# Two message-passing graph layers over 12500 nodes and 200000 edges

A Trainium2 kernel in raw Bass, and a series of changes to it. Each change is traced through the code, then its result is given.

Five engine queues run side by side and are ordered only by explicit semaphores; those in `from_one` start at one, so `done(n)` is n + 1. A sweep covers 196 edge chunks as 24 octets and a last group of four. The sync engine loads indices and features, gpsimd gathers source rows, the tensor engine forms products, window sums and projections, the scalar engine copies sums out of PSUM, and the vector engine mixes messages and adds each 112-node window into `acc`. Nodes are updated in 25 blocks of 500. When `early` is set, octet p of the scalar, vector and tensor engines also handles block p - 1, their last group handles block 23 and a closing loop handles block 24; the sync engine stores block p - 2 in octet p and blocks 22 to 24 in its closing loop. Otherwise the closing loops handle all 25.

## The inputs

The reference program's inputs, by name, type and shape:

~~~text
x: float32 [12500, 128]
src: int32 [200000]
dst: int32 [200000]
edge_attr_16: float32 [200000, 16]
edge_attr_6: float32 [200000, 6]
L0_gnn_W_rbf: float32 [128, 6]
L0_gnn_W1: float32 [128, 128]
L0_gnn_b1: float32 [128]
L0_gnn_W2: float32 [128, 128]
L0_gnn_b2: float32 [128]
L1_gnn_W1: float32 [272, 128]
L1_gnn_b1: float32 [128]
L1_gnn_W2: float32 [128, 128]
L1_gnn_b2: float32 [128]
L1_gnn_W3: float32 [256, 128]
L1_gnn_b3: float32 [128]
L1_gnn_W4: float32 [128, 128]
L1_gnn_b4: float32 [128]
~~~

## The kernel

This version passes the check below. Parts that the changes do not touch are left out, as marked.

~~~python
from contextlib import ExitStack
import numpy as np
import concourse.bass as bass
from concourse import mybir
F32 = mybir.dt.float32
BF16 = mybir.dt.bfloat16
I32 = mybir.dt.int32
ALU = mybir.AluOpType
ACT = mybir.ActivationFunctionType
AX_X = mybir.AxisListType.X
N_NODES, N_EDGES, HID = 12500, 200000, 128
N_RBF, N_EF = 6, 16
LN_EPS = 1e-5
RSQRT_SEED, NEWTON = 0x5F3759DF, 3
P = 128
ROWS = 125
NODE_TILES = N_NODES // ROWS
BT = 4
SPLIT = ROWS // 16 * 16
BN = BT * ROWS
BLOCKS = NODE_TILES // BT
PIECES = 5
PIECE_TILES = NODE_TILES // PIECES
PIECE_BLOCKS = BLOCKS // PIECES
POOL_TILES, DVE_TILES = BT, 2 * BT
K = 8
CHUNK = K * P
FULL = N_EDGES // CHUNK
TAIL = N_EDGES - FULL * CHUNK
TAIL_K = 4
TAIL_ROWS = TAIL // TAIL_K
N_CHUNKS = FULL + 1
RING = 4
GROUPS = N_CHUNKS // RING
OCTET = 2 * RING
OCTETS = GROUPS // 2
LEAD = 2
LAST_LEAD = 2
LEFT = BLOCKS - (OCTETS - 1)
WINDOW = P - N_EF
MIN_P = FULL // 3
assert OCTETS * 2 + 1 == GROUPS and LEFT == 2
assert TAIL_K * TAIL_ROWS == TAIL and GROUPS * RING == N_CHUNKS and MIN_P * 3 == FULL
def gnn_kernel(nc, x, dst, ids, ids_tail, rbf, rbf_tail, ef, ef_tail, w_rbf_t, w1_t, b1, w2_t, b2,
               m1, mb1, m2, mb2, m3, mb3, m4, mb4, out):
    h_table = nc.dram_tensor("h_table", (N_NODES, HID), F32).ap()
    a_table = nc.dram_tensor("a_table", (N_NODES, HID), F32).ap()
    b_table = nc.dram_tensor("b_table", (N_NODES + WINDOW, HID), F32).ap()
    lo_table = nc.dram_tensor("lo_table", (1, N_CHUNKS), F32).ap()
    hi_table = nc.dram_tensor("hi_table", (1, N_CHUNKS), F32).ap()
    with ExitStack() as ctx:
        def sb(name, shape, dt=F32):
            return ctx.enter_context(nc.sbuf_tensor(name, shape, dt))
        def sem(name):
            return ctx.enter_context(nc.semaphore(name))
        def sems(name, n):
            return [sem(f"{name}{i}") for i in range(n)]
        acc = sb("acc", [P, N_NODES + WINDOW])
        node_x = sb("node_x", [ROWS, NODE_TILES * HID])
        node_h = sb("node_h", [P, NODE_TILES * HID])
        gath = sb("gath", [P, RING, K, HID])
        lhs = sb("lhs", [P, RING, CHUNK])
# ... lines 63 to 77 left out
        span_i = sb("span_i", [1, 1], I32)
        start_node = sb("start_node", [1, OCTET * (OCTETS + 1)])
        slack = sb("slack", [1, N_CHUNKS])
        slack_min = sb("slack_min", [1, 1])
        span_slack = sb("span_slack", [1, 1])
        early_i = sb("early_i", [1, 1], I32)
        sums = sb("sums", [P, WINDOW])
        sums2 = sb("sums2", [P, WINDOW])
        deg = sb("deg", [1, WINDOW])
        ident = sb("ident", [P, P])
        ident_h = sb("ident_h", [P, P], BF16)
        ones_h = sb("ones_h", [P, 1], BF16)
        stats = sb("stats", [ROWS, PIECE_TILES, 6])
        half_sum = sb("half_sum", [ROWS, PIECE_TILES])
        diff = sb("diff", [ROWS, PIECE_TILES])
        squares = sb("squares", [ROWS, PIECE_TILES])
        neg_mean = sb("neg_mean", [ROWS, PIECE_TILES])
        var_eps = sb("var_eps", [ROWS, PIECE_TILES])
        newton = sb("newton", [ROWS, PIECE_TILES])
        seed = sb("seed", [ROWS, PIECE_TILES], I32)
        rstd = sb("rstd", [ROWS, NODE_TILES])
        nmr = sb("nmr", [ROWS, NODE_TILES])
# ... lines 100 to 107 left out
        m4_s = sb("m4_s", [P, HID])
        b1_s = sb("b1_s", [P, 1])
        mb3_s = sb("mb3_s", [P, 1])
        b2_s = sb("b2_s", [ROWS, HID])
# ... lines 112 to 114 left out
        psum = ctx.enter_context(nc.psum_tensor("psum", [P, 8, 512], F32))
# ... lines 116 to 118 left out
        lflat = lhs[:, :, :].rearrange("p r e -> p (r e)")
        u_buf = node_h[:, 0:BN]
        ht_buf = node_h[:, 512:512 + BN]
        h_buf = node_h[0:ROWS, 1024:1536]
        a_stage = node_h[0:ROWS, 1536:2048]
        b_stage = node_h[0:ROWS, 2048:2560]
        zeros = onehot[:, :, :, :].rearrange("p a k w -> p (a k w)")[0:WINDOW, 0:HID]
        ps_pre = psum[:, 0:2, :].rearrange("p a (k f) -> p (a k) f", f=HID)
# ... lines 127 to 134 left out
        ps_a, ps_b = psum[0:ROWS, 6, :], psum[0:ROWS, 7, :]
        ps_w4 = psum[0:ROWS, 6, :]
        def node_tiles(ap, j0, n):
            return ap[0:ROWS, bass.ds(j0 * HID, n * HID)]
        def table_rows(t, j0, n):
            return t[bass.ds(j0 * ROWS, n * ROWS), :].rearrange("(j p) f -> p j f", p=ROWS)
        waited = {name: sem(f"waited_{name}") for name in ("dve", "pool", "sp", "act")}
        x_loaded = sems("x_loaded", PIECES)
        dst_loaded = sem("dst_loaded")
        weights_loaded = sem("weights_loaded")
        extremes_ready = sem("extremes_ready")
        extremes_stored = sem("extremes_stored")
        extremes_loaded = sem("extremes_loaded")
# ... lines 148 to 161 left out
        dve_h_ready = sem("dve_h_ready")
        h_stored = sem("h_stored")
        bias_added = sem("bias_added")
        summed = sems("summed", 2)
# ... lines 166 to 205 left out
        N_WEIGHTS = 15 + RING
        H_STORES = 32 * (PIECES + 2)
# ... lines 208 to 210 left out
        def act_blocks_done(n):
            return min(PIECE_BLOCKS * (n + 1), DVE_J0 // BT)
        from_one = [*mixed, *acc_added, *sums_copied, turned_copied, w2_done, x2_ready, ht_copied,
                    xh_ready, b_ready, c_ready, a_stored, b_stored, w4_done, y_ready]
        def done(n):
            return n + 1
        def sweeps(eng):
            eng.wait_ge(span_ready, 2)
            widest = eng.value_load(span_i[0:1, 0:1], min_val=0, max_val=N_NODES - 1)
            return widest // WINDOW + 1
        def steer(eng):
            return eng.value_load(early_i[0:1, 0:1], min_val=0, max_val=1)
        def shape_of(i, r):
            return (TAIL_K, TAIL_ROWS) if i is LAST and r == RING - 1 else (K, P)
        LAST = "last"
        def number(i):
            return GROUPS - 1 if i is LAST else i
        def following(i, r):
            if r + 1 < RING:
                return i, r + 1
            return None if i is LAST else (i + 1, 0)
        def gathered_count(i, r):
            return 16 * K * number(i) + 16 * shape_of(i, r)[0]
        block = ctx.enter_context(nc.Block())
        @block.sync
        def _(sp):
            def load_nodes(tile, table, j0, n, done):
                dram = table_rows(table, j0, n)
                on_chip = tile.rearrange("p (j f) -> p j f", f=HID)
                for lo, hi in ((0, SPLIT), (SPLIT, ROWS)):
                    sp.dma_start(on_chip[lo:hi], dram[lo:hi]).then_inc(done, 16)
            def store_nodes(table, j0, n, tile, done):
                dram = table_rows(table, j0, n)
                on_chip = tile.rearrange("p (j f) -> p j f", f=HID)
                for lo, hi in ((0, SPLIT), (SPLIT, ROWS)):
                    sp.dma_start(dram[lo:hi], on_chip[lo:hi]).then_inc(done, 16)
            for n in range(PIECES):
                if n == 1:
                    sp.dma_start(dst3, dst[0:FULL * CHUNK].rearrange("(p k e) -> p k e", k=3, e=CHUNK)
                                 ).then_inc(dst_loaded, 16)
                    sp.dma_start(dst_t, dst[FULL * CHUNK:N_EDGES].rearrange("(a e) -> a e", a=1)
                                 ).then_inc(dst_loaded, 16)
                load_nodes(node_tiles(node_x, n * PIECE_TILES, PIECE_TILES), x, n * PIECE_TILES, PIECE_TILES,
                           x_loaded[n])
            for tile, src in ((w_rbf_s[:, :], w_rbf_t), (w1_s[:, :], w1_t), (w2_s[:, :], w2_t),
                              (m1a_s[:, :], m1[0:HID, :]), (m1b_s[:, :], m1[HID:2 * HID, :]),
                              (m2_s[:, :], m2), (m3a_s[:, :], m3[0:HID, :]), (m3b_s[:, :], m3[HID:2 * HID, :]),
                              (m4_s[:, :], m4), (b1_s[:, :], b1), (mb3_s[:, :], mb3), (mb2_s[:, :], mb2),
                              (b2_s[:, :], b2.partition_broadcast(ROWS)), (mb1_s[:, :], mb1.partition_broadcast(ROWS)),
                              (mb4_s[:, :], mb4.partition_broadcast(ROWS))):
                sp.dma_start(tile, src).then_inc(weights_loaded, 16)
            for r in range(RING):
                sp.dma_start(win_b[WINDOW:P, r, :], m1[2 * HID:2 * HID + N_EF, :]).then_inc(weights_loaded, 16)
# ... lines 264 to 269 left out
            sp.dma_start(chunk_lo[:, :], lo_table.partition_broadcast(P)).then_inc(extremes_loaded, 16)
            sp.dma_start(hi_row[:, :], hi_table).then_inc(extremes_loaded, 16)
            sp.wait_ge(zeros_ready, 1)
            sp.dma_start(b_table[N_NODES:N_NODES + WINDOW, :], zeros).then_inc(zeros_stored, 16)
            for n in range(PIECES - 1):
                sp.wait_ge(h_ready, act_blocks_done(n))
                store_nodes(h_table, n * PIECE_TILES, PIECE_TILES, node_tiles(node_h, n * PIECE_TILES, PIECE_TILES),
                            h_stored)
            for ready, count, j0, n in ((dve_h_ready, 1, DVE_J0, DVE_TILES),
                                        (h_ready, act_blocks_done(PIECES - 1), ACT_J0, DVE_J0 - ACT_J0),
                                        (pool_h_ready, 1, POOL_J0, POOL_TILES)):
                sp.wait_ge(ready, count)
                store_nodes(h_table, j0, n, node_tiles(node_h, j0, n), h_stored)
            n_sweeps = sweeps(sp)
            early = steer(sp)
            def load_chunk(layer, q, i, r):
                k, rows = shape_of(i, r)
                c = RING * number(i) + r
                sp.wait_ge(summed[layer], q * N_CHUNKS + c + 1)
                tail = k != K
                ids_src = ids_tail if tail else ids[bass.ds(c * P, P), :]
                sp.dma_start(idst[0:rows, r, 0:2 * k], ids_src).then_inc(ids_loaded[layer][r], 16)
                if layer == 0:
                    src = rbf_tail if tail else rbf[bass.ds(c * N_RBF, N_RBF), :]
                    sp.dma_start(lhs[0:N_RBF, r, 0:k * rows], src).then_inc(feats_loaded[0][r], 16)
                else:
                    src = ef_tail if tail else ef[bass.ds(c * N_EF, N_EF), :]
                    sp.dma_start(lhs[WINDOW:P, r, 0:k * rows], src).then_inc(feats_loaded[1][r], 16)
                    sp.wait_ge(b_stored, done(32 * BLOCKS))
                    base = sp.value_load(base_i[0:1, bass.ds(c, 1)], min_val=0, max_val=N_NODES)
                    sp.dma_start(win_b[0:WINDOW, r, :], b_table[bass.ds(base, WINDOW), :]
                                 ).then_inc(feats_loaded[1][r], 16)
            def store_ab(j):
                sp.wait_ge(a_ready, j + 1)
                store_nodes(a_table, j * BT, BT, a_stage, a_stored)
                sp.wait_ge(b_ready, done(j + 1))
                store_nodes(b_table, j * BT, BT, b_stage, b_stored)
            def store_out(j):
                sp.wait_ge(y_ready, done(j + 1))
                store_nodes(out, j * BT, BT, node_tiles(node_x, j * BT, BT), out_stored)
            def edge_sweeps(layer, store_block):
                with sp.Fori(0, n_sweeps) as q:
                    sp.wait_ge(window_ready[layer], q + 1)
                    sp.sem_inc(waited["sp"], 1)
                    for s in range(2 * OCTET):
                        load_chunk(layer, q, s // RING, s % RING)
                    with sp.Fori(2, OCTETS) as p:
                        for s in range(OCTET):
                            load_chunk(layer, q, 2 * p + s // RING, s % RING)
                            if s == RING:
                                with sp.If(early > 0):
                                    store_block(p - 2)
                    for r in range(RING):
                        load_chunk(layer, q, LAST, r)
                with sp.Fori(early * (BLOCKS - LEFT - 1), BLOCKS) as j:
                    store_block(j)
            edge_sweeps(0, store_ab)
            sp.wait_ge(zeros_stored, 16)
            edge_sweeps(1, store_out)
            sp.wait_ge(out_stored, 32 * BLOCKS)
            sp.wait_ge(h_stored, H_STORES)
            sp.wait_ge(weights_loaded, 16 * N_WEIGHTS)
        @block.gpsimd
        def _(pool):
            nc.gpsimd.iota(iota_w[:, :], pattern=[[1, WINDOW]], base=0, channel_multiplier=0,
                           allow_small_or_imprecise_dtypes=True).then_inc(consts_ready, 1)
            nc.gpsimd.iota(start_node[:, :].rearrange("p (a b) -> p a b", b=OCTET),
                           pattern=[[BN, OCTETS + 1], [0, OCTET]], base=0, channel_multiplier=0,
                           allow_small_or_imprecise_dtypes=True).then_inc(consts_ready, 1)
            nc.gpsimd.memset(ones_h[:, :], 1.0).then_inc(consts_ready, 1)
            nc.gpsimd.memset(ident[:, :], 0.0).then_inc(ident_zero, 1)
            nc.gpsimd.memset(ident_h[:, :], 0.0).then_inc(ident_zero, 1)
            nc.gpsimd.memset(zeros, 0.0).then_inc(zeros_ready, 1)
            pool.wait_ge(ident_zero, 2)
            nc.gpsimd.affine_select(out=ident[:, :], in_=ident[:, :], compare_op=ALU.not_equal, fill=1.0,
                                    base=0, pattern=[[-1, P]], channel_multiplier=1).then_inc(ident_ready, 1)
            nc.gpsimd.affine_select(out=ident_h[:, :], in_=ident_h[:, :], compare_op=ALU.not_equal, fill=1.0,
                                    base=0, pattern=[[-1, P]], channel_multiplier=1).then_inc(ident_ready, 1)
            nc.gpsimd.memset(acc[:, :], 0.0).then_inc(acc_zeroed, 1)
            pool.wait_ge(norm_ready, PIECES)
            for j in range(POOL_J0, NODE_TILES):
                nc.gpsimd.tensor_scalar(node_h[0:ROWS, j * HID:(j + 1) * HID], node_x[:, j * HID:(j + 1) * HID],
                                        rstd[:, j:j + 1], nmr[:, j:j + 1], ALU.mult, ALU.add
                                        ).then_inc(pool_h_step, 1)
            pool.wait_ge(pool_h_step, POOL_TILES)
            hv = node_tiles(node_h, POOL_J0, POOL_TILES)
            nc.gpsimd.tensor_scalar(hv, hv, 0.0, None, ALU.max).then_inc(pool_h_ready, 1)
            n_sweeps = sweeps(pool)
            def gather_group(layer, table, q, i):
                for r in range(RING):
                    k, rows = shape_of(i, r)
                    pool.wait_ge(ids_loaded[layer][r], 16 * (q * GROUPS + number(i) + 1))
                    pool.sem_inc(waited["pool"], 1)
                    for t in range(k):
                        pool.indirect_dma_start(
                            out=gath[0:rows, r, t, :], out_offset=None, in_=table,
                            in_offset=bass.IndirectOffsetOnAxis(ap=idst[0:rows, r, t:t + 1], axis=0),
                        ).then_inc(gathered[layer][r], 16)
            def edge_sweeps(layer, table):
                pool.sem_inc(counted_anew[layer], 1)
                with pool.Fori(0, n_sweeps) as q:
                    with pool.Fori(0, GROUPS - 1) as i:
                        gather_group(layer, table, q, i)
                    gather_group(layer, table, q, LAST)
                    for r in range(RING):
                        pool.wait_ge(gathered[layer][r], gathered_count(LAST, r))
                    pool.wait_ge(mixed[layer], done((q + 1) * N_CHUNKS))
                    pool.sem_inc(waited["pool"], 1)
                    nc.gpsimd.inc_swdge_sem(gathered[layer], [gathered_count(LAST, r) for r in range(RING)],
                                            mode="sub")
                    pool.sem_inc(counted_anew[layer], 1)
            pool.wait_ge(h_stored, H_STORES)
            edge_sweeps(0, h_table)
            pool.wait_ge(a_stored, done(32 * BLOCKS))
            edge_sweeps(1, a_table)
        @block.scalar
        def _(act):
            for s in from_one:
                act.sem_inc(s, 1)
            def normalise(j):
                for t in range(BT):
                    col = bass.ds(j * BT + t, 1)
                    last = nc.scalar.activation(node_tiles(node_h, j * BT + t, 1), node_tiles(node_x, j * BT + t, 1),
                                                ACT.Relu, bias=nmr[:, col], scale=rstd[:, col])
                last.then_inc(h_ready, 1)
            for n in range(PIECES):
                act.wait_ge(norm_ready, n + 1)
                normalise(n * PIECE_BLOCKS)
                with act.Fori(n * PIECE_BLOCKS + 1, act_blocks_done(n)) as j:
                    normalise(j)
            n_sweeps = sweeps(act)
            early = steer(act)
            def copy_sums(layer, g):
                act.wait_ge(summed[layer], RING + g + 1)
                if layer == 1:
                    nc.scalar.copy(deg[:, :], ps_deg)
                nc.scalar.copy(sums[:, :], ps_sum).then_inc(sums_copied[layer], 1)
            def silu_block(j, layer, bias):
                act.wait_ge(w4_done if layer else w2_done, done(j))
                act.sem_inc(waited["act"], 1)
                nc.scalar.activation(u_buf, acc[:, bass.ds(j * BN, BN)], ACT.Silu, **bias
                                     ).then_inc(v_ready if layer else u_ready, 1)
            def normalise2(j):
                act.wait_ge(norm2_ready, j + 1)
                act.wait_ge(xh_ready, done(j))
                act.sem_inc(waited["act"], 1)
                for t in range(BT):
                    last = nc.scalar.activation(h_buf[:, t * HID:(t + 1) * HID], node_tiles(node_x, j * BT + t, 1),
                                                ACT.Relu, bias=nmr[:, t:t + 1], scale=rstd[:, t:t + 1])
                last.then_inc(h2_ready, 1)
            def copy_ht(j):
                act.wait_ge(ht_ready, j + 1)
                nc.scalar.copy(ht_buf, ps_t).then_inc(ht_copied, 1)
            def keep_c(j):
                act.wait_ge(c_done, j + 1)
                act.sem_inc(waited["act"], 1)
                nc.scalar.activation(acc[:, bass.ds(j * BN, BN)], ps_c, ACT.Identity, bias=mb3_s[:, 0:1]
                                     ).then_inc(c_ready, 1)
            def block_part0(s, j, q=None):
                if s == 2:
                    if q is not None:
                        act.wait_ge(acc_added[0], done(q * N_CHUNKS + OCTET * (j + 1) + LEAD))
                    silu_block(j, 0, {"bias": b1_s[:, 0:1]})
                if s == 5:
                    normalise2(j)
                    copy_ht(j)
                if s == 7:
                    keep_c(j)
            with act.Fori(0, n_sweeps) as q:
                for s in range(OCTET):
                    copy_sums(0, q * N_CHUNKS + s)
                with act.Fori(1, OCTETS) as p:
                    for s in range(OCTET):
                        copy_sums(0, q * N_CHUNKS + p * OCTET + s)
                        if s in (2, 5, 7):
                            with act.If(early > 0):
                                block_part0(s, p - 1, q)
                with act.If(early > 0):
                    act.wait_ge(acc_added[0], done(q * N_CHUNKS + OCTETS * OCTET - LAST_LEAD))
                    block_part0(2, BLOCKS - LEFT)
                for r in range(RING):
                    copy_sums(0, q * N_CHUNKS + OCTETS * OCTET + r)
                    if r == 0:
                        with act.If(early > 0):
                            block_part0(5, BLOCKS - LEFT)
                            block_part0(7, BLOCKS - LEFT)
            act.wait_ge(acc_added[0], done(n_sweeps * N_CHUNKS))
            with act.Fori(early * (BLOCKS - 1), BLOCKS) as j:
                for s in (2, 5, 7):
                    block_part0(s, j)
            def copy_turned(q, i, r):
                k, rows = shape_of(i, r)
                g = q * N_CHUNKS + RING * number(i) + r
                act.wait_ge(feats_loaded[1][r], 32 * (q * GROUPS + number(i) + 1))
                act.wait_ge(turned, g + 1)
                nc.scalar.copy(lhs[0:WINDOW, r, 0:k * rows], ps_oht[0:WINDOW, 0:k * rows]).then_inc(turned_copied, 1)
            def silu_messages(q, i, r):
                k, rows = shape_of(i, r)
                act.wait_ge(mixed[1], done(q * N_CHUNKS + RING * number(i) + r + 1))
                nc.scalar.activation(gath[0:rows, r, 0:k, :], gath[0:rows, r, 0:k, :], ACT.Silu
                                     ).then_inc(messages_ready, 1)
            def copy_projection(g):
                act.wait_ge(projected[1], g + 1)
                nc.scalar.copy(sums2[:, :], ps_proj).then_inc(projection_copied, 1)
            def step(q, i, r, first=False):
                g = q * N_CHUNKS + RING * number(i) + r
                if not first:
                    copy_projection(g - 1)
                silu_messages(q, i, r)
                if following(i, r):
                    copy_turned(q, *following(i, r))
                copy_sums(1, g)
            with act.Fori(0, n_sweeps) as q:
                copy_turned(q, 0, 0)
                for s in range(OCTET):
                    step(q, s // RING, s % RING, first=(s == 0))
                with act.Fori(1, OCTETS) as p:
                    for s in range(OCTET):
                        step(q, 2 * p + s // RING, s % RING)
# ... lines 489 to 497 left out
                copy_projection((q + 1) * N_CHUNKS - 1)
            act.wait_ge(acc_added[1], done(n_sweeps * N_CHUNKS))
            with act.Fori(early * (BLOCKS - 1), BLOCKS) as j:
                silu_block(j, 1, {})
        @block.vector
        def _(dve):
            def tile_stats(j0, n):
                for t in range(n):
                    last = nc.vector.bn_stats(stats[:, t, :], node_tiles(node_x, j0 + t, 1))
                return last
            def rstd_of(n, at, step, before, ready):
                count = [before]
                def after(*instructions):
                    for ins in instructions:
                        ins.then_inc(step, 1)
                    count[0] += len(instructions)
                    dve.wait_ge(step, count[0])
                dve.wait_ge(step, before)
                mean_e, sq_e = stats[:, 0:n, 1], stats[:, 0:n, 2]
                mean_o, sq_o = stats[:, 0:n, 4], stats[:, 0:n, 5]
# ... lines 518 to 537 left out
            RSTD_STEPS = 9 + 3 * NEWTON
            for n in range(PIECES):
# ... lines 540 to 545 left out
                dve.wait_ge(x_loaded[n], 32)
                tile_stats(n * PIECE_TILES, PIECE_TILES).then_inc(stats_step, 1)
                rstd_of(PIECE_TILES, n * PIECE_TILES, stats_step, n * (RSTD_STEPS + 1) + 1, norm_ready)
            dve.wait_ge(norm_ready, PIECES)
# ... lines 550 to 565 left out
            nc.vector.tensor_scalar(slack[:, last:N_CHUNKS], chunk_lo[0:1, last:N_CHUNKS],
                                    -float(BN * (BLOCKS - 1)), None, ALU.add).then_inc(span_steps, 1)
            nc.vector.tensor_scalar(span_slack[:, :], span_max[:, :], -1.0, float(WINDOW - 1), ALU.mult, ALU.add
                                    ).then_inc(span_steps, 1)
# ... lines 570 to 578 left out
            def base_row(layer):
                nc.vector.tensor_scalar(base_i[:, :], win_lo[0:1, :], float(N_NODES), None, ALU.min
                                        ).then_inc(window_ready[layer], 1)
            def build_onehot(layer, q, i, r, chunks_summed):
                k, rows = shape_of(i, r)
# ... lines 584 to 593 left out
            def mix(layer, q, i, r):
                k, rows = shape_of(i, r)
                g = q * N_CHUNKS + RING * number(i) + r
                dve.wait_ge(products_ready[layer], g + 1)
                dve.wait_ge(gathered[layer][r], gathered_count(i, r))
                gv = gath[0:rows, r, 0:k, :]
                nc.vector.tensor_tensor(gv, gv, ps_pre[0:rows, 0:k, :], ALU.add if layer else ALU.mult
                                        ).then_inc(mixed[layer], 1)
            def add_window(layer, q, c):
                g = q * N_CHUNKS + c
                base = dve.value_load(base_i[0:1, bass.ds(c, 1)], min_val=0, max_val=N_NODES)
                dve.wait_ge(updated if layer else projected[0], g + 1)
                dve.wait_ge(acc_added[layer], done(g))
                av = acc[:, bass.ds(base, WINDOW)]
                nc.vector.tensor_tensor(av, av, ps_proj2 if layer else ps_proj, ALU.add
                                        ).then_inc(acc_added[layer], 1)
            def take_x2(j):
                dve.wait_ge(w2_done, done(j + 1))
                xb = node_tiles(node_x, j * BT, BT)
                nc.vector.tensor_tensor(xb, xb, ps_w2, ALU.add).then_inc(x2_ready, 1)
                dve.wait_ge(x2_ready, done(j + 1))
                dve.sem_inc(waited["dve"], 1)
                tile_stats(j * BT, BT).then_inc(stats2_step, 1)
                rstd_of(BT, 0, stats2_step, j * (RSTD_STEPS + 1) + 1, norm2_ready)
            def take_residual(j):
                dve.wait_ge(h2_ready, j + 1)
                xb = node_tiles(node_x, j * BT, BT)
                nc.vector.tensor_tensor(xb, xb, h_buf, ALU.add).then_inc(xh_step, 1)
                dve.wait_ge(xh_step, j + 1)
                xv = xb.rearrange("p (j f) -> p j f", f=HID)
                nc.vector.tensor_tensor(xv, xv, mb4_s[:, :].unsqueeze(1).broadcast_to([ROWS, BT, HID]), ALU.add
                                        ).then_inc(xh_ready, 1)
            def keep_ab(j):
                dve.wait_ge(a_done, j + 1)
                dve.wait_ge(a_stored, done(32 * j))
                nc.vector.tensor_copy(a_stage, ps_a).then_inc(a_ready, 1)
                dve.wait_ge(b_done, j + 1)
                dve.wait_ge(b_stored, done(32 * j))
                nc.vector.tensor_tensor(b_stage.rearrange("p (j f) -> p j f", f=HID),
                                        ps_b.rearrange("p (j f) -> p j f", f=HID),
                                        mb1_s[:, :].unsqueeze(1).broadcast_to([ROWS, BT, HID]), ALU.add
                                        ).then_inc(b_ready, 1)
            def block_part0(s, j):
                if s == 4:
                    take_x2(j)
                if s == 6:
                    take_residual(j)
                if s == 7:
                    keep_ab(j)
            def block_part1(s, j):
                if s == 4:
                    dve.wait_ge(w4_done, done(j + 1))
                    xb = node_tiles(node_x, j * BT, BT)
                    nc.vector.tensor_tensor(xb, xb, ps_w4, ALU.add).then_inc(y_ready, 1)
            def first_windows(layer):
                nc.vector.tensor_copy(win_lo[:, :], chunk_lo[:, :]).then_inc(window_step[layer], 1)
                dve.wait_ge(window_step[layer], 1)
                base_row(layer)
            def edge_sweeps(layer, block_part, parts, last_parts):
                def step(q, i, r, first=False):
                    c = RING * number(i) + r
                    mix(layer, q, i, r)
                    if following(i, r):
                        build_onehot(layer, q, *following(i, r), q * N_CHUNKS + c)
                    if not first:
                        add_window(layer, q, c - 1)
                with dve.Fori(0, n_sweeps) as q:
                    dve.wait_ge(window_ready[layer], q + 1)
                    dve.wait_ge(counted_anew[layer], q + 1)
                    build_onehot(layer, q, 0, 0, q * N_CHUNKS)
                    for s in range(OCTET):
                        step(q, s // RING, s % RING, first=(s == 0))
                    with dve.Fori(1, OCTETS) as p:
                        for s in range(OCTET):
                            step(q, 2 * p + s // RING, s % RING)
                            if s in parts:
                                with dve.If(early > 0):
                                    block_part(s, p - 1)
                    for r in range(RING):
                        if r in last_parts:
                            with dve.If(early > 0):
                                for s in last_parts[r]:
                                    block_part(s, BLOCKS - LEFT)
                        step(q, LAST, r)
                    add_window(layer, q, N_CHUNKS - 1)
                    dve.wait_ge(acc_added[layer], done((q + 1) * N_CHUNKS))
                    nc.vector.tensor_scalar(win_lo[:, :], win_lo[:, :], float(WINDOW), None, ALU.add
                                            ).then_inc(window_step[layer], 1)
                    dve.wait_ge(window_step[layer], q + 2)
                    base_row(layer)
                with dve.Fori(early * (BLOCKS - 1), BLOCKS) as j:
                    for s in parts:
                        block_part(s, j)
            first_windows(0)
            dve.wait_ge(weights_loaded, 16 * N_WEIGHTS)
            for n in range(PIECES):
                dve.wait_ge(h_ready, act_blocks_done(n))
                if n == PIECES - 1:
                    dve.wait_ge(pool_h_ready, 1)
                    dve.wait_ge(dve_h_ready, 1)
                xv = node_tiles(node_x, n * PIECE_TILES, PIECE_TILES).rearrange("p (j f) -> p j f", f=HID)
                nc.vector.tensor_tensor(xv, xv, b2_s[:, :].unsqueeze(1).broadcast_to([ROWS, PIECE_TILES, HID]),
                                        ALU.add).then_inc(bias_added, 1)
            dve.wait_ge(acc_zeroed, 1)
            dve.wait_ge(zeros_stored, 16)
            dve.wait_ge(bias_added, PIECES)
            edge_sweeps(0, block_part0, (4, 6, 7), {0: (4,), 1: (6,), 2: (7,)})
            dve.wait_ge(c_ready, done(BLOCKS))
            first_windows(1)
            edge_sweeps(1, block_part1, (4,), {1: (4,)})
        @block.tensor
        def _(pe):
            pe.wait_ge(weights_loaded, 16 * N_WEIGHTS)
            pe.wait_ge(consts_ready, 3)
            pe.wait_ge(ident_ready, 2)
            for layer in range(2):
                pe.sem_inc(summed[layer], RING)
            n_sweeps = sweeps(pe)
            early = steer(pe)
            def turn(q, i, r):
                k, rows = shape_of(i, r)
                g = q * N_CHUNKS + RING * number(i) + r
                pe.wait_ge(turned_copied, done(g))
                pe.wait_ge(onehot_ready[1], g + 1)
                oh = onehot[0:rows, r % 2, 0:k, :].bitcast(BF16)
                for t in range(k):
                    last = nc.tensor.transpose(ps_oht[0:WINDOW, t * rows:(t + 1) * rows],
                                               oh[:, t, 1:2 * WINDOW:2], ident_h[0:rows, 0:rows])
                last.then_inc(turned, 1)
# ... lines 723 to 756 left out
            def project(layer, g):
                pe.wait_ge(sums_copied[layer], done(g + 1))
                pe.wait_ge(acc_added[layer], done(g))
                if layer == 0:
                    nc.tensor.matmul(ps_proj, w1_s[:, :], sums[:, :], start=True, stop=True).then_inc(projected[0], 1)
                    return
                nc.tensor.matmul(ps_proj, m2_s[:, :], sums[:, :], start=True, stop=False)
                nc.tensor.matmul(ps_proj, mb2_s[:, :], deg[:, :], start=False, stop=True).then_inc(projected[1], 1)
                pe.wait_ge(projection_copied, g + 1)
                nc.tensor.matmul(ps_proj2, m3b_s[:, :], sums2[:, :], start=True, stop=True).then_inc(updated, 1)
            def block_product(j, into, weights, finished):
                for t in range(BT):
                    last = nc.tensor.matmul(into[:, t * HID:(t + 1) * HID], u_buf[:, t * ROWS:(t + 1) * ROWS],
                                            weights, start=True, stop=True)
                last.then_inc(finished, 1)
            def turn_h(j):
                pe.wait_ge(x2_ready, done(j + 1))
                pe.wait_ge(h2_ready, j + 1)
                for t in range(BT):
                    last = nc.tensor.transpose(ps_t[:, t * ROWS:(t + 1) * ROWS], h_buf[:, t * HID:(t + 1) * HID],
                                               ident[0:ROWS, 0:ROWS])
                last.then_inc(ht_ready, 1)
            def times_w1_w3(j):
                pe.wait_ge(ht_copied, done(j + 1))
                pe.wait_ge(b_ready, done(j))
                for into, weights, finished in ((ps_a, m1a_s, a_done), (ps_b, m1b_s, b_done)):
                    for t in range(BT):
                        last = nc.tensor.matmul(into[:, t * HID:(t + 1) * HID], ht_buf[:, t * ROWS:(t + 1) * ROWS],
                                                weights[:, :], start=True, stop=True)
                    last.then_inc(finished, 1)
                pe.wait_ge(c_ready, done(j))
                nc.tensor.matmul(ps_c, m3a_s[:, :], ht_buf, start=True, stop=True).then_inc(c_done, 1)
            def block_part0(s, j):
                if s == 3:
                    pe.wait_ge(u_ready, j + 1)
                    pe.wait_ge(ht_copied, done(j))
                    block_product(j, ps_w2, w2_s[:, :], w2_done)
                if s == 5:
                    turn_h(j)
                if s == 6:
                    times_w1_w3(j)
            def block_part1(s, j):
                if s == 3:
                    pe.wait_ge(v_ready, j + 1)
                    pe.wait_ge(y_ready, done(j))
                    block_product(j, ps_w4, m4_s[:, :], w4_done)
            def edge_sweeps(layer, block_part, parts, last_parts):
                def step(q, i, r, first=False):
                    if not first:
                        project(layer, q * N_CHUNKS + RING * number(i) + r - 1)
                    if layer and following(i, r):
                        turn(q, *following(i, r))
                    sum_messages(layer, q, i, r)
                    if following(i, r):
                        products(layer, q, *following(i, r))
                with pe.Fori(0, n_sweeps) as q:
                    if layer:
                        turn(q, 0, 0)
                    products(layer, q, 0, 0)
                    for s in range(OCTET):
                        step(q, s // RING, s % RING, first=(s == 0))
                    with pe.Fori(1, OCTETS) as p:
                        for s in range(OCTET):
                            step(q, 2 * p + s // RING, s % RING)
                            if s in parts:
                                with pe.If(early > 0):
                                    block_part(s, p - 1)
                    for r in range(RING):
                        if r in last_parts:
                            with pe.If(early > 0):
                                for s in last_parts[r]:
                                    block_part(s, BLOCKS - LEFT)
                        step(q, LAST, r)
                    project(layer, (q + 1) * N_CHUNKS - 1)
                with pe.Fori(early * (BLOCKS - 1), BLOCKS) as j:
                    for s in parts:
                        block_part(s, j)
            edge_sweeps(0, block_part0, (3, 5, 6), {0: (3,), 1: (5, 6)})
            edge_sweeps(1, block_part1, (3,), {0: (3,)})
def kernel(**inputs):
    import concourse.bacc as _bacc
    from concourse.bass_utils import run_bass_kernel_spmd as _run
    a = {k: np.asarray(v) for k, v in inputs.items()}
    full = FULL * CHUNK
    def by_chunk(v):
        return v[:full].reshape(FULL * P, K), v[full:].reshape(TAIL_ROWS, TAIL_K)
    def features(v):
        n = v.shape[1]
        body = v[:full].reshape(FULL, P, K, n).transpose(0, 3, 2, 1).reshape(FULL * n, CHUNK)
        tail = v[full:].reshape(TAIL_ROWS, TAIL_K, n).transpose(2, 1, 0).reshape(n, TAIL)
        return body, tail
    (src, src_tail), (dst, dst_tail) = by_chunk(a["src"]), by_chunk(a["dst"])
    rbf, rbf_tail = features(a["edge_attr_6"])
    ef, ef_tail = features(a["edge_attr_16"])
    laid = {
        "x": a["x"], "dst": a["dst"],
        "ids": np.concatenate([src, dst], axis=1), "ids_tail": np.concatenate([src_tail, dst_tail], axis=1),
        "rbf": rbf, "rbf_tail": rbf_tail, "ef": ef, "ef_tail": ef_tail,
        "w_rbf_t": a["L0_gnn_W_rbf"].T, "w1_t": a["L0_gnn_W1"].T, "b1": a["L0_gnn_b1"][:, None],
        "w2_t": a["L0_gnn_W2"].T, "b2": a["L0_gnn_b2"][None, :],
        "m1": a["L1_gnn_W1"], "mb1": a["L1_gnn_b1"][None, :], "m2": a["L1_gnn_W2"], "mb2": a["L1_gnn_b2"][None, :],
        "m3": a["L1_gnn_W3"], "mb3": a["L1_gnn_b3"][:, None], "m4": a["L1_gnn_W4"], "mb4": a["L1_gnn_b4"][None, :],
    }
    nc = _bacc.Bacc("TRN2", target_bir_lowering=False, num_devices=1)
    arrays, args = {}, []
    for name, v in laid.items():
        v = np.ascontiguousarray(v)
        arrays[f"in_{name}"] = v
        args.append(nc.dram_tensor(f"in_{name}", v.shape, mybir.dt.from_np(v.dtype), kind="ExternalInput").ap())
    out = nc.dram_tensor("out_0", (N_NODES, HID), F32, kind="ExternalOutput").ap()
    gnn_kernel(nc, *args, out)
    r = _run(nc, [arrays], core_ids=[0])
    return r.results[0]["out_0"]
~~~

## The check

Each version is built for the chip and then run in the instruction-level simulator with its race detector on. The run must end, and the outputs must be finite and agree with the reference within bounds. A version can fail by a data race (a PSUM bank conflict among them), a semaphore race, a deadlock, NaN or inf, wrong values, a read of memory that it has not written, or a refusal by the build. The simulator fills memory that was never written with NaN and refuses most reads of bytes that still belong to an earlier tile.

## Change 1, to the kernel above

~~~diff
--- before.py
+++ after.py
@@ -81,6 +81,7 @@
         slack_min = sb("slack_min", [1, 1])
         span_slack = sb("span_slack", [1, 1])
         early_i = sb("early_i", [1, 1], I32)
+        warm = sb("warm", [1, 1])
         sums = sb("sums", [P, WINDOW])
         sums2 = sb("sums2", [P, WINDOW])
         deg = sb("deg", [1, WINDOW])
@@ -449,10 +450,11 @@
                     block_part0(2, BLOCKS - LEFT)
                 for r in range(RING):
                     copy_sums(0, q * N_CHUNKS + OCTETS * OCTET + r)
-                    if r == 0:
-                        with act.If(early > 0):
-                            block_part0(5, BLOCKS - LEFT)
-                            block_part0(7, BLOCKS - LEFT)
+                    for last_r, s in ((0, 5), (2, 7)):
+                        if r == last_r:
+                            with act.If(early > 0):
+                                block_part0(s, BLOCKS - LEFT)
+            nc.scalar.activation(warm[:, :], b1_s[0:1, 0:1], ACT.Silu)
             act.wait_ge(acc_added[0], done(n_sweeps * N_CHUNKS))
             with act.Fori(early * (BLOCKS - 1), BLOCKS) as j:
                 for s in (2, 5, 7):
@@ -670,17 +672,19 @@
                                 with dve.If(early > 0):
                                     block_part(s, p - 1)
                     for r in range(RING):
+                        step(q, LAST, r)
                         if r in last_parts:
                             with dve.If(early > 0):
                                 for s in last_parts[r]:
                                     block_part(s, BLOCKS - LEFT)
-                        step(q, LAST, r)
                     add_window(layer, q, N_CHUNKS - 1)
                     dve.wait_ge(acc_added[layer], done((q + 1) * N_CHUNKS))
                     nc.vector.tensor_scalar(win_lo[:, :], win_lo[:, :], float(WINDOW), None, ALU.add
                                             ).then_inc(window_step[layer], 1)
                     dve.wait_ge(window_step[layer], q + 2)
                     base_row(layer)
+                if layer == 0:
+                    first_windows(1)
                 with dve.Fori(early * (BLOCKS - 1), BLOCKS) as j:
                     for s in parts:
                         block_part(s, j)
@@ -697,9 +701,8 @@
             dve.wait_ge(acc_zeroed, 1)
             dve.wait_ge(zeros_stored, 16)
             dve.wait_ge(bias_added, PIECES)
-            edge_sweeps(0, block_part0, (4, 6, 7), {0: (4,), 1: (6,), 2: (7,)})
+            edge_sweeps(0, block_part0, (4, 6, 7), {0: (4,), 1: (6, 7)})
             dve.wait_ge(c_ready, done(BLOCKS))
-            first_windows(1)
             edge_sweeps(1, block_part1, (4,), {1: (4,)})
         @block.tensor
         def _(pe):
@@ -776,7 +779,7 @@
                     last = nc.tensor.transpose(ps_t[:, t * ROWS:(t + 1) * ROWS], h_buf[:, t * HID:(t + 1) * HID],
                                                ident[0:ROWS, 0:ROWS])
                 last.then_inc(ht_ready, 1)
-            def times_w1_w3(j):
+            def times_w1(j):
                 pe.wait_ge(ht_copied, done(j + 1))
                 pe.wait_ge(b_ready, done(j))
                 for into, weights, finished in ((ps_a, m1a_s, a_done), (ps_b, m1b_s, b_done)):
@@ -784,6 +787,7 @@
                         last = nc.tensor.matmul(into[:, t * HID:(t + 1) * HID], ht_buf[:, t * ROWS:(t + 1) * ROWS],
                                                 weights[:, :], start=True, stop=True)
                     last.then_inc(finished, 1)
+            def times_w3(j):
                 pe.wait_ge(c_ready, done(j))
                 nc.tensor.matmul(ps_c, m3a_s[:, :], ht_buf, start=True, stop=True).then_inc(c_done, 1)
             def block_part0(s, j):
@@ -794,7 +798,9 @@
                 if s == 5:
                     turn_h(j)
                 if s == 6:
-                    times_w1_w3(j)
+                    times_w1(j)
+                if s == 7:
+                    times_w3(j)
             def block_part1(s, j):
                 if s == 3:
                     pe.wait_ge(v_ready, j + 1)
@@ -831,7 +837,7 @@
                 with pe.Fori(early * (BLOCKS - 1), BLOCKS) as j:
                     for s in parts:
                         block_part(s, j)
-            edge_sweeps(0, block_part0, (3, 5, 6), {0: (3,), 1: (5, 6)})
+            edge_sweeps(0, block_part0, (3, 5, 6, 7), {0: (3,), 1: (5, 6), 3: (7,)})
             edge_sweeps(1, block_part1, (3,), {0: (3,)})
 def kernel(**inputs):
     import concourse.bacc as _bacc
~~~

The change splits `times_w1_w3` into `times_w1` and `times_w3`, shifts the layer-0 block parts within the last group, adds a `warm` activation, and calls `first_windows(1)` inside `edge_sweeps`. Two things are to be checked: whether the last `base_row(0)` has finished reading `win_lo` before `first_windows(1)` overwrites it, and whether the last group's waits on `c_done`, `x2_ready` and `b_ready` form no cycle.

Each layer-0 sweep ends with an add into `win_lo`, a wait on `window_step[0]`, and `base_row(layer)`, which reads `win_lo[0:1, :]` and increments `window_ready[0]`. `first_windows(0)` gives one increment and each sweep one more, so only the count `n_sweeps + 1` reports the last read. The loop head waits for `q + 1`, which never exceeds `n_sweeps`. Right after the loop, `first_windows(1)` copies `chunk_lo` over `win_lo`. The nearest wait in front covers the add, not the read after it. The Trainium skill's VectorE page says the drain between Vector instructions is no data-visibility fence. The staleness measured there is a read after a write; for this write after a read, the check's rule is what is broken.

In the last group, `x2_ready` for block 23 follows vector step r = 0 and tensor part 3. `times_w1` needs `ht_copied` of block 23 and `b_ready` of block 22, not `b_ready` of block 23. `times_w3` at r = 3 stands behind tensor step r = 2, whose `project` needs chunk 193 copied and chunk 192 added, both issued at r = 1. These waits form no circle; the unordered overwrite of `win_lo` is the race.

Verdict: it fails with a data race.

Result: the version failed with a data race.

~~~text
RaceCondition: Single-core race (core 0)
WRITE(win_lo) without proper synchronization with prior op READ(win_lo) which is DVE instruction #1682, but this WRITE is only synchronized with DVE instructions through #1681.
Prior Instruction I-4183 : DVE TensorScalarPtr wait:S[window_step0]>=R[DVE_tmp_4180] out=[dt.int32@base_i_set:[[196, 1], [1, 196]]] in=[dt.float32@win_lo_set:[[196, 1], [1, 196]], 12500] op0=AluOpType.min reverse0=False op1=AluOpType.bypass reverse1=False apply_transpose=False is_tensor_scalar_addr=False is_scalar_tensor_tensor=False is_tensor_tensor_scan=False negate_second_output=False  update:S[window_ready0]++1
Current Instruction I-4190 : DVE TensorCopy out=[dt.float32@win_lo_set:[[196, 128], [1, 196]]] in=[dt.float32@chunk_lo_set:[[196, 128], [1, 196]]]  update:S[window_step1]++1
~~~

## Change 2, to the kernel above

~~~diff
--- before.py
+++ after.py
@@ -81,6 +81,7 @@
         slack_min = sb("slack_min", [1, 1])
         span_slack = sb("span_slack", [1, 1])
         early_i = sb("early_i", [1, 1], I32)
+        warm = sb("warm", [1, 1])
         sums = sb("sums", [P, WINDOW])
         sums2 = sb("sums2", [P, WINDOW])
         deg = sb("deg", [1, WINDOW])
@@ -449,10 +450,11 @@
                     block_part0(2, BLOCKS - LEFT)
                 for r in range(RING):
                     copy_sums(0, q * N_CHUNKS + OCTETS * OCTET + r)
-                    if r == 0:
-                        with act.If(early > 0):
-                            block_part0(5, BLOCKS - LEFT)
-                            block_part0(7, BLOCKS - LEFT)
+                    for last_r, s in ((0, 5), (2, 7)):
+                        if r == last_r:
+                            with act.If(early > 0):
+                                block_part0(s, BLOCKS - LEFT)
+            nc.scalar.activation(warm[:, :], b1_s[0:1, 0:1], ACT.Silu)
             act.wait_ge(acc_added[0], done(n_sweeps * N_CHUNKS))
             with act.Fori(early * (BLOCKS - 1), BLOCKS) as j:
                 for s in (2, 5, 7):
@@ -670,17 +672,21 @@
                                 with dve.If(early > 0):
                                     block_part(s, p - 1)
                     for r in range(RING):
+                        step(q, LAST, r)
                         if r in last_parts:
                             with dve.If(early > 0):
                                 for s in last_parts[r]:
                                     block_part(s, BLOCKS - LEFT)
-                        step(q, LAST, r)
                     add_window(layer, q, N_CHUNKS - 1)
                     dve.wait_ge(acc_added[layer], done((q + 1) * N_CHUNKS))
                     nc.vector.tensor_scalar(win_lo[:, :], win_lo[:, :], float(WINDOW), None, ALU.add
                                             ).then_inc(window_step[layer], 1)
                     dve.wait_ge(window_step[layer], q + 2)
                     base_row(layer)
+                if layer == 0:
+                    dve.wait_ge(window_ready[0], n_sweeps + 1)
+                    dve.sem_inc(waited["dve"], 1)
+                    first_windows(1)
                 with dve.Fori(early * (BLOCKS - 1), BLOCKS) as j:
                     for s in parts:
                         block_part(s, j)
@@ -697,9 +703,8 @@
             dve.wait_ge(acc_zeroed, 1)
             dve.wait_ge(zeros_stored, 16)
             dve.wait_ge(bias_added, PIECES)
-            edge_sweeps(0, block_part0, (4, 6, 7), {0: (4,), 1: (6,), 2: (7,)})
+            edge_sweeps(0, block_part0, (4, 6, 7), {0: (4,), 1: (6, 7)})
             dve.wait_ge(c_ready, done(BLOCKS))
-            first_windows(1)
             edge_sweeps(1, block_part1, (4,), {1: (4,)})
         @block.tensor
         def _(pe):
@@ -776,7 +781,7 @@
                     last = nc.tensor.transpose(ps_t[:, t * ROWS:(t + 1) * ROWS], h_buf[:, t * HID:(t + 1) * HID],
                                                ident[0:ROWS, 0:ROWS])
                 last.then_inc(ht_ready, 1)
-            def times_w1_w3(j):
+            def times_w1(j):
                 pe.wait_ge(ht_copied, done(j + 1))
                 pe.wait_ge(b_ready, done(j))
                 for into, weights, finished in ((ps_a, m1a_s, a_done), (ps_b, m1b_s, b_done)):
@@ -784,6 +789,7 @@
                         last = nc.tensor.matmul(into[:, t * HID:(t + 1) * HID], ht_buf[:, t * ROWS:(t + 1) * ROWS],
                                                 weights[:, :], start=True, stop=True)
                     last.then_inc(finished, 1)
+            def times_w3(j):
                 pe.wait_ge(c_ready, done(j))
                 nc.tensor.matmul(ps_c, m3a_s[:, :], ht_buf, start=True, stop=True).then_inc(c_done, 1)
             def block_part0(s, j):
@@ -794,7 +800,9 @@
                 if s == 5:
                     turn_h(j)
                 if s == 6:
-                    times_w1_w3(j)
+                    times_w1(j)
+                if s == 7:
+                    times_w3(j)
             def block_part1(s, j):
                 if s == 3:
                     pe.wait_ge(v_ready, j + 1)
@@ -831,7 +839,7 @@
                 with pe.Fori(early * (BLOCKS - 1), BLOCKS) as j:
                     for s in parts:
                         block_part(s, j)
-            edge_sweeps(0, block_part0, (3, 5, 6), {0: (3,), 1: (5, 6)})
+            edge_sweeps(0, block_part0, (3, 5, 6, 7), {0: (3,), 1: (5, 6), 3: (7,)})
             edge_sweeps(1, block_part1, (3,), {0: (3,)})
 def kernel(**inputs):
     import concourse.bacc as _bacc
~~~

The change splits `times_w1_w3`, shifts block parts within the last group, adds a `warm` activation, and calls `first_windows(1)` inside `edge_sweeps` after a wait on `window_ready[0]`. Two things are to be checked: whether the last group's waits between the scalar, vector and tensor engines form no cycle, and whether `window_ready[0]` reaches `n_sweeps + 1` exactly when the last `base_row(0)` is done.

With `early` set and q = 0, scalar part 2 for block 23 waits for `acc_added[0]` at 191, the adds through chunk 189, all issued in the octets. Its `u_ready` feeds tensor part 3 at r = 0, whose `w2_done` feeds vector part 4 after step r = 0. Scalar part 5 then supplies `h2_ready` and `ht_copied` to tensor parts 5 and 6 at r = 1, beside `b_ready` of block 22. Vector step r = 1 needs chunk 192 projected behind those parts; vector parts 6 and 7 follow. `times_w3` at r = 3 stands behind tensor step r = 2, whose `project` needs chunk 193 copied at scalar r = 1 and chunk 192 added. Scalar part 7 waits for it after copying chunk 194, which the next `project` needs. No circle closes.

In the printed lines only `base_row` increments `window_ready[0]`, on its own instruction: once in `first_windows(0)` and once per sweep, `n_sweeps + 1` in all. The new wait therefore passes only when the last read of `win_lo` by `base_row(0)` is complete, and the copy in `first_windows(1)` comes behind it.

Verdict: it passes the check.

Result: the version passed the check.

## Change 3, on top of change 2

This one passes the check and is taken as given; later changes start from it.

~~~diff
--- before.py
+++ after.py
@@ -445,12 +445,14 @@
                         if s in (2, 5, 7):
                             with act.If(early > 0):
                                 block_part0(s, p - 1, q)
+                                if s == 7:
+                                    block_part0(8, p - 1)
                 with act.If(early > 0):
                     act.wait_ge(acc_added[0], done(q * N_CHUNKS + OCTETS * OCTET - LAST_LEAD))
                     block_part0(2, BLOCKS - LEFT)
                 for r in range(RING):
                     copy_sums(0, q * N_CHUNKS + OCTETS * OCTET + r)
-                    for last_r, s in ((0, 5), (2, 7)):
+                    for last_r, s in ((0, 5), (2, 8), (2, 7)):
                         if r == last_r:
                             with act.If(early > 0):
                                 block_part0(s, BLOCKS - LEFT)
~~~

## Change 4, on top of change 3

~~~diff
--- before.py
+++ after.py
@@ -139,6 +139,11 @@
             return ap[0:ROWS, bass.ds(j0 * HID, n * HID)]
         def table_rows(t, j0, n):
             return t[bass.ds(j0 * ROWS, n * ROWS), :].rearrange("(j p) f -> p j f", p=ROWS)
+        def store_nodes(eng, table, j0, n, tile, done):
+            dram = table_rows(table, j0, n)
+            on_chip = tile.rearrange("p (j f) -> p j f", f=HID)
+            for lo, hi in ((0, SPLIT), (SPLIT, ROWS)):
+                eng.dma_start(dram[lo:hi], on_chip[lo:hi]).then_inc(done, 16)
         waited = {name: sem(f"waited_{name}") for name in ("dve", "pool", "sp", "act")}
         x_loaded = sems("x_loaded", PIECES)
         dst_loaded = sem("dst_loaded")
@@ -240,11 +245,6 @@
                 on_chip = tile.rearrange("p (j f) -> p j f", f=HID)
                 for lo, hi in ((0, SPLIT), (SPLIT, ROWS)):
                     sp.dma_start(on_chip[lo:hi], dram[lo:hi]).then_inc(done, 16)
-            def store_nodes(table, j0, n, tile, done):
-                dram = table_rows(table, j0, n)
-                on_chip = tile.rearrange("p (j f) -> p j f", f=HID)
-                for lo, hi in ((0, SPLIT), (SPLIT, ROWS)):
-                    sp.dma_start(dram[lo:hi], on_chip[lo:hi]).then_inc(done, 16)
             for n in range(PIECES):
                 if n == 1:
                     sp.dma_start(dst3, dst[0:FULL * CHUNK].rearrange("(p k e) -> p k e", k=3, e=CHUNK)
@@ -274,13 +274,13 @@
             sp.dma_start(b_table[N_NODES:N_NODES + WINDOW, :], zeros).then_inc(zeros_stored, 16)
             for n in range(PIECES - 1):
                 sp.wait_ge(h_ready, act_blocks_done(n))
-                store_nodes(h_table, n * PIECE_TILES, PIECE_TILES, node_tiles(node_h, n * PIECE_TILES, PIECE_TILES),
+                store_nodes(sp, h_table, n * PIECE_TILES, PIECE_TILES, node_tiles(node_h, n * PIECE_TILES, PIECE_TILES),
                             h_stored)
             for ready, count, j0, n in ((dve_h_ready, 1, DVE_J0, DVE_TILES),
                                         (h_ready, act_blocks_done(PIECES - 1), ACT_J0, DVE_J0 - ACT_J0),
                                         (pool_h_ready, 1, POOL_J0, POOL_TILES)):
                 sp.wait_ge(ready, count)
-                store_nodes(h_table, j0, n, node_tiles(node_h, j0, n), h_stored)
+                store_nodes(sp, h_table, j0, n, node_tiles(node_h, j0, n), h_stored)
             n_sweeps = sweeps(sp)
             early = steer(sp)
             def load_chunk(layer, q, i, r):
@@ -300,14 +300,12 @@
                     base = sp.value_load(base_i[0:1, bass.ds(c, 1)], min_val=0, max_val=N_NODES)
                     sp.dma_start(win_b[0:WINDOW, r, :], b_table[bass.ds(base, WINDOW), :]
                                  ).then_inc(feats_loaded[1][r], 16)
-            def store_ab(j):
+            def store_a(j):
                 sp.wait_ge(a_ready, j + 1)
-                store_nodes(a_table, j * BT, BT, a_stage, a_stored)
-                sp.wait_ge(b_ready, done(j + 1))
-                store_nodes(b_table, j * BT, BT, b_stage, b_stored)
+                store_nodes(sp, a_table, j * BT, BT, a_stage, a_stored)
             def store_out(j):
                 sp.wait_ge(y_ready, done(j + 1))
-                store_nodes(out, j * BT, BT, node_tiles(node_x, j * BT, BT), out_stored)
+                store_nodes(sp, out, j * BT, BT, node_tiles(node_x, j * BT, BT), out_stored)
             def edge_sweeps(layer, store_block):
                 with sp.Fori(0, n_sweeps) as q:
                     sp.wait_ge(window_ready[layer], q + 1)
@@ -324,7 +322,7 @@
                         load_chunk(layer, q, LAST, r)
                 with sp.Fori(early * (BLOCKS - LEFT - 1), BLOCKS) as j:
                     store_block(j)
-            edge_sweeps(0, store_ab)
+            edge_sweeps(0, store_a)
             sp.wait_ge(zeros_stored, 16)
             edge_sweeps(1, store_out)
             sp.wait_ge(out_stored, 32 * BLOCKS)
@@ -426,6 +424,9 @@
                 act.sem_inc(waited["act"], 1)
                 nc.scalar.activation(acc[:, bass.ds(j * BN, BN)], ps_c, ACT.Identity, bias=mb3_s[:, 0:1]
                                      ).then_inc(c_ready, 1)
+            def store_b(j):
+                act.wait_ge(b_ready, done(j + 1))
+                store_nodes(act, b_table, j * BT, BT, b_stage, b_stored)
             def block_part0(s, j, q=None):
                 if s == 2:
                     if q is not None:
@@ -436,6 +437,8 @@
                     copy_ht(j)
                 if s == 7:
                     keep_c(j)
+                if s == 8:
+                    store_b(j)
             with act.Fori(0, n_sweeps) as q:
                 for s in range(OCTET):
                     copy_sums(0, q * N_CHUNKS + s)
@@ -459,7 +462,7 @@
             nc.scalar.activation(warm[:, :], b1_s[0:1, 0:1], ACT.Silu)
             act.wait_ge(acc_added[0], done(n_sweeps * N_CHUNKS))
             with act.Fori(early * (BLOCKS - 1), BLOCKS) as j:
-                for s in (2, 5, 7):
+                for s in (2, 5, 7, 8):
                     block_part0(s, j)
             def copy_turned(q, i, r):
                 k, rows = shape_of(i, r)
~~~

The change moves the `b_table` stores from the sync engine to a scalar-engine `store_b`, run as part 8, and shares one `store_nodes` between engines. Two things are to be checked: whether `store_b` runs once per block on every path, so that `b_stored` meets its waits, and whether the scalar engine's wait on `b_ready` before the last group's `keep_c` can always be satisfied.

`store_b(j)` issues two DMAs of 16 increments, 32 per block. With `early` set, the octets store blocks 0 to 22, the pair `(2, 8)` stores 23 and the final loop stores 24; otherwise the final loop stores all 25. `b_stored` starts at one and ends at 801, the `done(32 * BLOCKS)` that `load_chunk` awaits. `keep_ab(j)` awaits block j - 1's full count before refilling `b_stage`, and the Trainium skill's DMA page makes the full count the sign that data landed. Every `store_nodes` call now passes `sp` or `act` first.

In the last group, `store_b(23)` follows the copy of chunk 194 and needs `b_ready` at 25, from `keep_ab(23)` after vector step r = 1. That needs tensor part 6 at r = 1, fed by scalar part 5 at r = 0, and block 22's stores. `store_b(22)` was issued in octet 23; `store_a(22)` follows sync loads that wait for `summed[0]` up to 196, sums through chunk 191. None of these depends on `keep_c(23)`, so the wait is met and `keep_c` follows.

Verdict: it passes the check.

Result: the version passed the check.

## Change 5, on top of change 3

~~~diff
--- before.py
+++ after.py
@@ -139,6 +139,11 @@
             return ap[0:ROWS, bass.ds(j0 * HID, n * HID)]
         def table_rows(t, j0, n):
             return t[bass.ds(j0 * ROWS, n * ROWS), :].rearrange("(j p) f -> p j f", p=ROWS)
+        def store_nodes(eng, table, j0, n, tile, done):
+            dram = table_rows(table, j0, n)
+            on_chip = tile.rearrange("p (j f) -> p j f", f=HID)
+            for lo, hi in ((0, SPLIT), (SPLIT, ROWS)):
+                eng.dma_start(dram[lo:hi], on_chip[lo:hi]).then_inc(done, 16)
         waited = {name: sem(f"waited_{name}") for name in ("dve", "pool", "sp", "act")}
         x_loaded = sems("x_loaded", PIECES)
         dst_loaded = sem("dst_loaded")
@@ -240,11 +245,6 @@
                 on_chip = tile.rearrange("p (j f) -> p j f", f=HID)
                 for lo, hi in ((0, SPLIT), (SPLIT, ROWS)):
                     sp.dma_start(on_chip[lo:hi], dram[lo:hi]).then_inc(done, 16)
-            def store_nodes(table, j0, n, tile, done):
-                dram = table_rows(table, j0, n)
-                on_chip = tile.rearrange("p (j f) -> p j f", f=HID)
-                for lo, hi in ((0, SPLIT), (SPLIT, ROWS)):
-                    sp.dma_start(dram[lo:hi], on_chip[lo:hi]).then_inc(done, 16)
             for n in range(PIECES):
                 if n == 1:
                     sp.dma_start(dst3, dst[0:FULL * CHUNK].rearrange("(p k e) -> p k e", k=3, e=CHUNK)
@@ -274,13 +274,13 @@
             sp.dma_start(b_table[N_NODES:N_NODES + WINDOW, :], zeros).then_inc(zeros_stored, 16)
             for n in range(PIECES - 1):
                 sp.wait_ge(h_ready, act_blocks_done(n))
-                store_nodes(h_table, n * PIECE_TILES, PIECE_TILES, node_tiles(node_h, n * PIECE_TILES, PIECE_TILES),
+                store_nodes(sp, h_table, n * PIECE_TILES, PIECE_TILES, node_tiles(node_h, n * PIECE_TILES, PIECE_TILES),
                             h_stored)
             for ready, count, j0, n in ((dve_h_ready, 1, DVE_J0, DVE_TILES),
                                         (h_ready, act_blocks_done(PIECES - 1), ACT_J0, DVE_J0 - ACT_J0),
                                         (pool_h_ready, 1, POOL_J0, POOL_TILES)):
                 sp.wait_ge(ready, count)
-                store_nodes(h_table, j0, n, node_tiles(node_h, j0, n), h_stored)
+                store_nodes(sp, h_table, j0, n, node_tiles(node_h, j0, n), h_stored)
             n_sweeps = sweeps(sp)
             early = steer(sp)
             def load_chunk(layer, q, i, r):
@@ -300,14 +300,12 @@
                     base = sp.value_load(base_i[0:1, bass.ds(c, 1)], min_val=0, max_val=N_NODES)
                     sp.dma_start(win_b[0:WINDOW, r, :], b_table[bass.ds(base, WINDOW), :]
                                  ).then_inc(feats_loaded[1][r], 16)
-            def store_ab(j):
+            def store_a(j):
                 sp.wait_ge(a_ready, j + 1)
-                store_nodes(a_table, j * BT, BT, a_stage, a_stored)
-                sp.wait_ge(b_ready, done(j + 1))
-                store_nodes(b_table, j * BT, BT, b_stage, b_stored)
+                store_nodes(sp, a_table, j * BT, BT, a_stage, a_stored)
             def store_out(j):
                 sp.wait_ge(y_ready, done(j + 1))
-                store_nodes(out, j * BT, BT, node_tiles(node_x, j * BT, BT), out_stored)
+                store_nodes(sp, out, j * BT, BT, node_tiles(node_x, j * BT, BT), out_stored)
             def edge_sweeps(layer, store_block):
                 with sp.Fori(0, n_sweeps) as q:
                     sp.wait_ge(window_ready[layer], q + 1)
@@ -324,7 +322,7 @@
                         load_chunk(layer, q, LAST, r)
                 with sp.Fori(early * (BLOCKS - LEFT - 1), BLOCKS) as j:
                     store_block(j)
-            edge_sweeps(0, store_ab)
+            edge_sweeps(0, store_a)
             sp.wait_ge(zeros_stored, 16)
             edge_sweeps(1, store_out)
             sp.wait_ge(out_stored, 32 * BLOCKS)
@@ -426,6 +424,9 @@
                 act.sem_inc(waited["act"], 1)
                 nc.scalar.activation(acc[:, bass.ds(j * BN, BN)], ps_c, ACT.Identity, bias=mb3_s[:, 0:1]
                                      ).then_inc(c_ready, 1)
+            def store_b(j):
+                act.wait_ge(b_ready, done(j + 1))
+                store_nodes(act, b_table, j * BT, BT, b_stage, b_stored)
             def block_part0(s, j, q=None):
                 if s == 2:
                     if q is not None:
@@ -436,6 +437,8 @@
                     copy_ht(j)
                 if s == 7:
                     keep_c(j)
+                if s == 8:
+                    store_b(j)
             with act.Fori(0, n_sweeps) as q:
                 for s in range(OCTET):
                     copy_sums(0, q * N_CHUNKS + s)
@@ -686,8 +689,6 @@
                     dve.wait_ge(window_step[layer], q + 2)
                     base_row(layer)
                 if layer == 0:
-                    dve.wait_ge(window_ready[0], n_sweeps + 1)
-                    dve.sem_inc(waited["dve"], 1)
                     first_windows(1)
                 with dve.Fori(early * (BLOCKS - 1), BLOCKS) as j:
                     for s in parts:
@@ -830,7 +831,8 @@
                             step(q, 2 * p + s // RING, s % RING)
                             if s in parts:
                                 with pe.If(early > 0):
-                                    block_part(s, p - 1)
+                                    for part in parts[s]:
+                                        block_part(part, p - 1)
                     for r in range(RING):
                         if r in last_parts:
                             with pe.If(early > 0):
@@ -840,9 +842,10 @@
                     project(layer, (q + 1) * N_CHUNKS - 1)
                 with pe.Fori(early * (BLOCKS - 1), BLOCKS) as j:
                     for s in parts:
-                        block_part(s, j)
-            edge_sweeps(0, block_part0, (3, 5, 6, 7), {0: (3,), 1: (5, 6), 3: (7,)})
-            edge_sweeps(1, block_part1, (3,), {0: (3,)})
+                        for part in parts[s]:
+                            block_part(part, j)
+            edge_sweeps(0, block_part0, {3: (3,), 5: (5,), 6: (6, 7)}, {0: (3,), 1: (5, 6), 3: (7,)})
+            edge_sweeps(1, block_part1, {3: (3,)}, {0: (3,)})
 def kernel(**inputs):
     import concourse.bacc as _bacc
     from concourse.bass_utils import run_bass_kernel_spmd as _run
~~~

The change moves the `b_table` stores to a scalar-engine `store_b`, regroups the tensor engine's parts, and drops the `window_ready[0]` wait before `first_windows(1)`. Two things are to be checked: whether the last `base_row(0)` has finished reading `win_lo` before `first_windows(1)` overwrites it, and whether `store_b` runs for every block, so that `b_stored` reaches `done(32 * BLOCKS)`.

The last `base_row(0)` reads `win_lo[0:1, :]` and reports itself by raising `window_ready[0]` to `n_sweeps + 1`. The diff removes the vector engine's wait for that count. The wait left on it, `dve.wait_ge(window_ready[layer], q + 1)`, asks for at most `n_sweeps`, reached before the last sweep starts. `first_windows(1)` then overwrites `win_lo` with the `window_step[0]` wait as the nearest in front, and that covers the earlier add. The Trainium skill's VectorE page says the drain between Vector instructions is no data-visibility fence. It measures stale reads after writes; for this write after a read, the check's rule is what is broken.

A second fault lies in the scalar engine's final loop, still `for s in (2, 5, 7):`. With `early` set, `store_b` covers blocks 0 to 23 and `b_stored` stops at 1 + 24 * 32 = 769, short of the 801 that layer 1's `load_chunk` awaits. With `early` clear it never runs, and `keep_ab(1)` awaits 33 against 1. Both stalls lie in or beyond the vector engine's closing block loop, which follows `first_windows(1)`, so the race on `win_lo` is met first.

Verdict: it fails with a data race.

Result: the version failed with a data race.

~~~text
RaceCondition: Single-core race (core 0)
WRITE(win_lo) without proper synchronization with prior op READ(win_lo) which is DVE instruction #1682, but this WRITE is only synchronized with DVE instructions through #1681.
Prior Instruction I-4199 : DVE TensorScalarPtr wait:S[window_step0]>=R[DVE_tmp_4196] out=[dt.int32@base_i_set:[[196, 1], [1, 196]]] in=[dt.float32@win_lo_set:[[196, 1], [1, 196]], 12500] op0=AluOpType.min reverse0=False op1=AluOpType.bypass reverse1=False apply_transpose=False is_tensor_scalar_addr=False is_scalar_tensor_tensor=False is_tensor_tensor_scan=False negate_second_output=False  update:S[window_ready0]++1
Current Instruction I-4206 : DVE TensorCopy out=[dt.float32@win_lo_set:[[196, 128], [1, 196]]] in=[dt.float32@chunk_lo_set:[[196, 128], [1, 196]]]  update:S[window_step1]++1
~~~
